# A change to a kernel

A Trainium2 kernel in raw Bass. Each change is traced through the code before it is run; then its result is given, and at the end why.

## The inputs

From the reference program:

~~~python
kernel_name = 'mk_metaformer_d2_conv_nchw128_r4_e8d652'
~~~

The reference program's inputs, by name, type and shape:

~~~text
x: float32 [8, 32, 64, 64]
L0_conv_w1_real: float32 [32, 32, 32, 32]
L0_conv_w1_imag: float32 [32, 32, 32, 32]
L0_conv_w2_real: float32 [32, 32, 32, 32]
L0_conv_w2_imag: float32 [32, 32, 32, 32]
L0_ffn_gate_w: float32 [16, 32]
L0_ffn_gate_b: float32 [16]
L0_ffn_weight1: float32 [16, 33, 128]
L0_ffn_weight2: float32 [16, 129, 32]
L1_conv_w_d: float32 [32, 32, 9]
L1_conv_b_d: float32 [32]
L1_conv_w_u: float32 [32, 32, 9]
L1_conv_b_u: float32 [32]
L1_conv_w_r: float32 [32, 32, 9]
L1_conv_b_r: float32 [32]
L1_conv_w_l: float32 [32, 32, 9]
L1_conv_b_l: float32 [32]
L1_ffn_gate_w: float32 [16, 32]
L1_ffn_gate_b: float32 [16]
L1_ffn_weight1: float32 [16, 33, 128]
L1_ffn_weight2: float32 [16, 129, 32]
~~~

## The kernel

This version passes the check below. Parts that the changes do not touch are left out, as marked.

~~~python
from contextlib import ExitStack
import numpy as np
import concourse.bass as bass
from concourse import mybir
B, C, H, W = 8, 32, 64, 64
P = 128
BL, BH = P // C, B * C // P
TOK = H * W
KY = W // 2
NE, NHID = 16, 128
Q = 4
HO = H // Q
TAPS = 9
NT = TOK // P
BANK = 512
NW = 4
WRUN = W // NW
HB, MO = B // 2, P // 2
KYC = 4
NCH = KY // KYC
X8 = H // 2 // Q
WCOLS = 2 * X8 * KYC * 2 * C
NF = BH * TOK
LN_C_EPS, LN_T_EPS = (1e-6, 1e-6), 1e-5
MASKED = -3.0e38
F32 = mybir.dt.float32
BF16 = mybir.dt.bfloat16
ALU = mybir.AluOpType
ACT = mybir.ActivationFunctionType
AX_X = mybir.AxisListType.X
def build_kernel(nc, x_in, dft, wspec, conv_w, conv_b, gate_w, gate_b, w1, w2, b2, own, out):
    with ExitStack() as ctx:
        def sb(name, shape, dt=F32):
            return ctx.enter_context(nc.sbuf_tensor(name, shape, dt))
        def sem(name):
            return ctx.enter_context(nc.semaphore(name))
        RA, RB, RCD = sb("RA", [P, NF]), sb("RB", [P, NF]), sb("RCD", [P, 2 * NF])
        RC, RD = RCD[:, 0:NF], RCD[:, NF:2 * NF]
        RE = sb("RE", [P, 3 * WCOLS])
        PS = ctx.enter_context(nc.psum_tensor("PS", [P, 8, BANK], F32))
        dft_sb = sb("dft_sb", [P, 6, P])
        centre, ident, fwd_w, fwd_h, inv_h, inv_w = (dft_sb[:, i, :] for i in range(6))
        own_sb = sb("own_sb", [P, B])
        conv_sb = sb("conv_sb", [P, 4, 3, P])
        convb_sb, negb_sb = sb("convb_sb", [P, 4]), sb("negb_sb", [P, 4])
        gate_sb = sb("gate_sb", [P, 2, BL * NE])
        proj = sb("proj", [P, 2, P + BL * NE])
        gateb_sb = sb("gateb_sb", [P, 2])
        w1_sb = sb("w1_sb", [C + 1, NE, NHID])
        w2_sb, b2_sb = sb("w2_sb", [P, 2, NE, C]), sb("b2_sb", [C, 2, NE])
        eps_sb = sb("eps_sb", [P, 2])
        sums, std, rstd = sb("sums", [P, 256]), sb("std", [P, 256]), sb("rstd", [P, 256])
        cand, top8 = sb("cand", [P, 4 * 8]), sb("top8", [P, 8])
        negmax, expsum, rsum = sb("negmax", [P, 1]), sb("expsum", [P, 1]), sb("rsum", [P, 1])
        ones = sb("ones", [1, C])
        rs_row, rs_rep = sb("rs_row", [1, P]), sb("rs_rep", [C, P])
        pooled = sb("pooled", [C + 1, B, NE])
        hid = sb("hid", [P, NE, B])
        eout = sb("eout", [C, B, NE])
        espread = sb("espread", [P, B, C])
        warm = sb("warm", [P, P], BF16)
        s_x = [sem(f"x_loaded{i}") for i in range(8)]
        s_dft, s_par = sem("dft_loaded"), sem("params_loaded")
# ... lines 64 to 67 left out
        s_gp, s_gpc = sem("gate_projected"), sem("gate_copied")
# ... lines 69 to 85 left out
        s_rt, s_rr = sem("rsum_turned"), sem("rsum_row_copied")
        s_rb, s_rp = sem("rsum_spread"), sem("rsum_rep_copied")
        s_pl, s_pc = sem("pooled_full"), sem("pooled_copied")
        s_h, s_g = sem("hidden_full"), sem("gelu_done")
        s_o, s_ob = sem("experts_full"), sem("experts_biased")
        s_ot, s_os = sem("experts_turned"), sem("experts_spread")
        s_sc, s_ad = sem("scatter_full"), sem("scatter_added")
        s_ff, s_fd = sem("follower_full"), sem("follower_drained")
        s_st, s_cv = sem("state_ready"), sem("conv_ready")
        s_row, s_arc, s_pad = sem("row_fetched"), sem("row_archived"), sem("state_zeroed")
        s_ph = [sem(f"columns_in{j}") for j in range(Q)]
        s_php = [sem(f"columns_in_pool{j}") for j in range(Q)]
        s_co = [sem(f"conv_out{i}") for i in range(NW)]
        s_cop = sem("conv_out_pool")
        s_x3, s_x3d, s_out = sem("conv_added_pool"), sem("conv_added_dve"), sem("stored")
        N_SET, N_PAR = 5, 7
        def blk(region, n):
            return region[:, n * P:(n + 1) * P]
        def banks(b0, nb):
            return PS[:, b0:b0 + nb, :].rearrange("p k c -> p (k c)")
        XB = RB[:, :].rearrange("p (s x z r q b) -> p s x z r q b", s=2, x=X8, z=2 * KYC, r=2, q=Q)
        Z = RCD[:, :].rearrange("p (c x w n) -> p c x w n", c=NCH, x=X8, w=2)
        V = RA[:, :].rearrange("p (c x a r n) -> p c x a r n", c=NCH, x=X8, a=2, r=2)
        V_of_b = RA[:, :].rearrange("p (c m b) -> p c m b", c=NCH, b=B)
        WR = RE[:, :].rearrange("p (s a x y n) -> p s a x y n", s=3, a=2, x=X8, y=KYC)
        imtmp = RE[:, 0:2 * 1024].rearrange("p (s n) -> p s n", s=2)
        square = RE[:, 2 * WCOLS:3 * WCOLS].rearrange("p (s n) -> p s n", s=2)
        LT = RD[:, 0:TOK].rearrange("p (t h n) -> p t h n", h=BH, t=NT)
        L = (RB[:, 0:TOK], RC[:, 0:TOK])
        L2, E = RD[:, 0:TOK], RD[:, TOK:2 * TOK]
        WTOK = RE[:, 0:WCOLS].rearrange("p (t n) -> p t n", t=NT)
        XW = RD.rearrange("p (i b o v) -> p i b o v", i=Q, b=B, o=HO)
        XV = RE[:, 0:NF].rearrange("p (j b o v) -> p j b o v", j=Q, b=B, o=HO)
        XF = RB[:, :].rearrange("p (v j b o) -> p (v j) b o", v=HO, j=Q, b=B)
        CO = RD.rearrange("p (k i w t o) -> p k i w t o", k=NW, i=Q, w=WRUN, t=BH)
        X3 = RA[:, :].rearrange("p (k t i w o) -> p k t i w o", k=NW, t=BH, i=Q, w=WRUN)
        state = RE[:, 2 * WCOLS + 3072:2 * WCOLS + 3072 + 4 * B * (HO + 2)].rearrange(
            "p (s b v) -> p s b v", s=4, b=B)
        rowb = RE[:, NF:NF + 4 * P].rearrange("p (s b v) -> p s b v", s=4, b=B)
        def by_run(ap, k):
            return ap.rearrange("p (o i w) -> p i w o", o=HO, i=Q)[:, :, W - WRUN * (k + 1):W - WRUN * k, :]
        G_T1 = 0
        G_LT = (8, 12)
        LN0, EX0 = (0, 16), (8, 24)
        POOL_GROUPS = (1, 3, 5)
        LNS, EXS = (0, 13), (8, 21)
        def slot(j):
            return banks(2 * (j % 4), 2)
        def wait_drained(eng, j):
            eng.wait_ge(s_da, j // 2 + 1)
            if j >= 1:
                eng.wait_ge(s_dd, (j + 1) // 2)
        def wait_one_drained(eng, j):
            eng.wait_ge(s_dd if j % 2 else s_da, j // 2 + 1)
        def turn_slot(g):
            return banks(2 * (g % 2), 2)
        def dft_slot(g):
            return banks(4 + 2 * (g % 2), 2)
        def f1_pairs(g, i):
            o = RC.rearrange("p (t k r h) -> p t h r k", t=BH, k=KY, r=2)[:, g // 4, 16 * (g % 4):16 * (g % 4) + 16]
            return [(o, i.rearrange("p (h r k) -> p h r k", r=2, k=KY))]
        def t1_pairs(j):
            g = j - G_T1
            return [(RA[:, 1024 * g:1024 * g + 1024], slot(j))]
        def xb_pairs(c, first):
            pairs = []
            for bl in (first, first + 1):
# ... lines 153 to 158 left out
        def z_bank(c, k):
            return RCD[:, 2048 * c + BANK * k:2048 * c + BANK * (k + 1)]
        def t2_pairs(c):
            pairs = []
            for bh in range(BH):
                o = RB[:, :].rearrange("p (t k b o) -> p t b k o", t=BH, k=KY, b=BL)[:, bh, :, KYC * c:KYC * c + KYC]
                i = turn_slot(c)[:, BANK * bh:BANK * (bh + 1)].rearrange("p (b y o) -> p b y o", b=BL, y=KYC)
                pairs.append((o, i))
            return pairs
        def if2_pairs(g):
            o = RD.rearrange("p (t h r k) -> p t k r h", t=BH, h=H, r=2)[:, g % 2, 8 * (g // 2):8 * (g // 2) + 8]
            return [(o, dft_slot(g).rearrange("p (k r h) -> p k r h", k=8, r=2))]
        def t3_pairs(g):
            return [(RB[:, 1024 * g:1024 * g + 1024], turn_slot(g))]
        def xw_pairs(g, i):
            i = i.rearrange("p (b o i v) -> p i b o v", b=BL, o=4, i=Q)
            return [(XW[:, k, :, 4 * (g % 4):4 * (g % 4) + 4, :].rearrange("p (b t) o v -> p t b o v", t=BH)[:, g // 4],
                     i[:, k]) for k in range(Q)]
        FED = (5, 9)
        def ln_slot(g):
            return banks(2 * (g % 4), 2)
        def lt_pair(l, j):
            g = j - G_LT[l]
            if l == 0:
                return L[0][:, 1024 * g:1024 * g + 1024], slot(j)
            return by_run(L[1], g), slot(j).rearrange("p (i w o) -> p i w o", i=Q, w=WRUN)
        def part(x, l, g):
            if l == 0:
                return x[:, 1024 * g:1024 * g + 1024]
            return x.rearrange("p (h w) -> p h w", w=W)[:, :, W - WRUN * (g + 1):W - WRUN * g]
        CW = (E, RC[:, TOK:2 * TOK])
        def centred(l, g):
            return RB[:, 1024 * (7 - g):1024 * (8 - g)] if l else RA[:, 1024 * g:1024 * g + 1024]
        def row_count(s, t):
            return 127 * (s // 2) + 63 * (s % 2) + t + 1
        def half_count(s, t, h):
            return 2 * row_count(s, t) - 1 + h
        def state_slot(s, u):
            return (u + 3 * (s % 2)) % 4
        def conv_bank(u, h):
            return PS[:, 2 * h + u % 2, 0:HB * HO].rearrange("p (b v) -> p b v", b=HB)
        def row_at(image, s, q, u):
            if s % 2:
                q, u = HO - 1 - q, Q - 1 - u
            if image is XF:
                return XF[:, bass.ds(Q * q + u, 1)].rearrange("p a b o -> p (a b) o")
            qs = bass.ds(q, 1)
            if image is XW:
                return XW[:, u, :, qs, :].rearrange("p b o v -> p b (o v)")
            return XV[:, u, :, :, qs].rearrange("p b o v -> p b (o v)")
        SRC, DST = (XW, XW, XV, XF), (XW, XW, XF, XF)
        MOVED = (5, 5, 4, 2)
        def on_pool(n, m):
            return m == 3 or (m == 2 and n % 2 == 0)
        def wait_columns(eng, j):
            share = sum(on_pool(j, i) for i in range(Q))
            eng.wait_ge(s_ph[j], 16 * (Q * len(MOVED) - share))
            eng.wait_ge(s_php[j], 16 * share)
        def move_rows(eng, n, mine, sems):
            o1 = HO - sum(MOVED[:n])
            o0 = o1 - MOVED[n]
            eng.wait_ge(s_arc, 63 + 63 - Q * o0)
            for j in range(Q):
                for i in range(Q):
                    if mine(j, i):
                        eng.dma_start(XV[C * i:C * i + C, j, :, o0:o1, :],
                                      XW[C * j:C * j + C, i, :, o0:o1, :]).then_inc(sems[j], 16)
        def move_columns(eng, v0, v1, mine, done):
            k = NW - 1 - v0 // (HO // NW)
            w0 = Q * v0 % WRUN
            eng.wait_ge(s_arc, 3 * 63 + 63 - Q * v0)
            for i in range(Q):
                for bl in range(BL):
                    if mine(i, bl):
                        eng.dma_start(CO[C * bl:C * bl + C, k, i, w0:w0 + Q * (v1 - v0)],
                                      XF[C * i:C * i + C, Q * v0:Q * v1, BH * bl:BH * bl + BH, :]
                                      ).then_inc(done, 16)
        def add_conv(eng, k, bh, done):
            eng.tensor_tensor(X3[:, k, bh], CO[:, k, :, :, bh], by_run(RC[:, TOK * bh:TOK * (bh + 1)], k),
                              ALU.add).then_inc(done, 1)
        block = ctx.enter_context(nc.Block())
        @block.sync
        def _(sp):
            for g in range(8):
                sp.dma_start(RA[:, 1024 * g:1024 * g + 1024], x_in[:, 1024 * g:1024 * g + 1024]).then_inc(s_x[g], 16)
            for c in range(2):
                sp.dma_start(RE[:, WCOLS * c:WCOLS * (c + 1)], wspec[c]).then_inc(s_wc[c], 16)
            for o, i in ((conv_sb, conv_w), (convb_sb, conv_b), (gate_sb, gate_w), (gateb_sb, gate_b),
                         (w2_sb, w2), (b2_sb, b2), (own_sb, own)):
                sp.dma_start(o[:], i).then_inc(s_par, 16)
            sp.dma_start(w1_sb[:], w1[0]).then_inc(s_w1[0], 16)
            for c in range(2, NCH):
                if c == 2:
                    sp.wait_ge(s_sum, 8)
                else:
                    sp.wait_ge(s_mix, 4 * (c - 2))
                sp.dma_start(RE[:, WCOLS * (c % 3):WCOLS * (c % 3 + 1)], wspec[c]).then_inc(s_wc[c % 3], 16)
            sp.wait_ge(s_t0, NCH)
            sp.wait_ge(s_t1, NCH)
            sp.dma_start(RC, x_in).then_inc(s_xr, 16)
            sp.wait_ge(s_h, 1)
            sp.dma_start(w1_sb[:], w1[1]).then_inc(s_w1[1], 16)
            for n in range(len(MOVED)):
                move_rows(sp, n, lambda j, i: n < len(MOVED) - 1 or not on_pool(j, i), s_ph)
            for k in range(3):
                move_columns(sp, 12 - 4 * k, 16 - 4 * k, lambda i, bl: True, s_co[k])
            move_columns(sp, 2, 4, lambda i, bl: True, s_co[3])
            move_columns(sp, 0, 2, lambda i, bl: not on_pool(i, bl), s_co[3])
            for i in range(2 * NW):
                halves = out.rearrange("p (k t a n) -> p k a t n", k=NW, t=BH, a=2)
                done = RA[:, :].rearrange("p (k t a n) -> p k a t n", k=NW, t=BH, a=2)
                sp.wait_ge(s_ad, 16 + 2 * (i + 1))
                sp.dma_start(halves[:, i // 2, i % 2], done[:, i // 2, i % 2]).then_inc(s_out, 16)
            sp.wait_ge(s_out, 16 * 2 * NW)
        @block.gpsimd
        def _(pool):
            pool.memset(RB[:, :], 0.0).then_inc(s_zero, 1)
            def squares(l):
                for g in POOL_GROUPS:
                    pool.wait_ge(s_xc, 8 * l + g + 1)
                    pool.wait_ge(s_sum, EX0[l] + g - 1)
                    xc = centred(l, g)
                    pool.tensor_tensor(square[:, 1, 0:1024], xc, xc, ALU.mult).then_inc(s_sqp, 1)
            squares(0)
            pool.memset(state, 0.0).then_inc(s_pad, 1)
            move_rows(pool, len(MOVED) - 1, on_pool, s_php)
            for k in range(NW - 1):
                pool.wait_ge(s_co[k], 16 * Q * BL)
                for bh in range(BH):
                    add_conv(pool, k, bh, s_x3)
            move_columns(pool, 0, 2, on_pool, s_cop)
            squares(1)
        @block.tensor
        def _(pe):
            def group(j, ins, rhs):
                for n, lhs in enumerate(ins):
                    if rhs is None:
                        m = pe.transpose(blk(slot(j), n), lhs, ident)
                    else:
                        m = pe.matmul(blk(slot(j), n), lhs, rhs, start=True, stop=True)
                m.then_inc(s_full, 1)
            def centre_group(ln, g):
                if ln == 0:
                    pe.wait_ge(s_x[g], 16)
                else:
                    pe.wait_ge(s_ad, 2 * g + 2 if g < 2 else 16)
                if g >= 4:
                    pe.wait_ge(s_fd, 8 * ln + g - 3)
                for n in range(8):
                    if ln == 0:
# ... lines 309 to 314 left out
            def norm_tokens(ln, follow):
                def follower(g):
                    pe.wait_ge(s_nrm, 8 * ln + g + 1)
                    follow(g).then_inc(s_ff, 1)
                if ln == 1:
                    follower(0)
                for g in range(2 * ln, 4):
                    centre_group(ln, g)
                for g in range(ln, 8):
                    follower(g)
                    if 1 <= g < 5:
                        centre_group(ln, g + 3)
            def keep_warm(bank, n):
                for _ in range(n):
                    pe.matmul(PS[:, bank, 0:P], warm[:, :], warm[:, :], start=True, stop=True)
# ... lines 330 to 332 left out
            def dft_w(g):
                for n in range(8):
                    m = pe.matmul(blk(ln_slot(g), n), blk(RD, 8 * g + n), fwd_w, start=True, stop=True)
                return m
            norm_tokens(0, dft_w)
            pe.wait_ge(s_fd, 8)
            pe.wait_ge(s_par, 16 * N_PAR)
            for l in range(2):
                m = pe.matmul(PS[:, 6 + l, 0:BL * NE], centre, gate_sb[:, l, :], start=True, stop=True)
            m.then_inc(s_gp, 1)
            for g in range(8):
                if g == 3:
                    pe.wait_ge(s_gpc, 1)
                if g >= 4:
                    wait_one_drained(pe, G_T1 + g - 4)
# ... lines 348 to 361 left out
            def mix(c):
# ... lines 363 to 365 left out
                for k in range(4):
                    if c >= 1:
                        pe.wait_ge(s_md if k < 2 else s_ma, 2 * (c - 1) + k % 2 + 1)
                    for n in range(8):
                        x, y = divmod(8 * k + n, KYC)
# ... lines 371 to 383 left out
            for c in range(NCH):
                if c == 0:
                    pe.wait_ge(s_xbd, NCH)
                    pe.wait_ge(s_xba, NCH)
                pe.wait_ge(s_md, 2 * NCH if c else 2)
                pe.wait_ge(s_ma, 2 * NCH if c else 2)
                for w, full, read in ((1, s_t1, s_tmp), (0, s_t0, s_comb)):
                    if c >= 2:
# ... lines 392 to 396 left out
            def turn(g, ins):
                for n, lhs in enumerate(ins):
                    m = pe.transpose(blk(turn_slot(g), n), lhs, ident)
                m.then_inc(s_tf, 1)
            def turn_spectrum(c):
                pe.wait_ge(s_comb, max(c + 1, NCH - 1))
                if c >= 2:
                    pe.wait_ge(s_td, c - 1)
                turn(c, [V_of_b[:, c, :, b] for b in range(B)])
            def dft_h(g):
                pe.wait_ge(s_td, 2 * (g // 2) + 2)
                if g >= 2:
                    pe.wait_ge(s_dr, g - 1)
                for n in range(8):
                    m = pe.matmul(blk(dft_slot(g), n), blk(RB, KY * (g % 2) + 8 * (g // 2) + n), inv_h,
                                  start=True, stop=True)
                m.then_inc(s_df, 1)
# ... lines 414 to 422 left out
            def turn_image(g):
                if g == 0:
                    pe.wait_ge(s_dr, 7)
                if g == 4:
                    pe.wait_ge(s_dr, 8)
                pe.wait_ge(s_td, 8 + max(g - 1, 0))
                turn(g, [blk(RD, 8 * g + n) for n in range(8)])
            def dft_w_back(g):
                pe.wait_ge(s_td, 8 + g + 1)
                if g < 2:
                    pe.wait_ge(s_dr, 7 + g)
                else:
                    pe.wait_ge(s_res, g - 1)
                for n in range(8):
                    m = pe.matmul(blk(dft_slot(g), n), blk(RB, 8 * g + n), inv_w, start=True, stop=True)
                m.then_inc(s_if1, 1)
            turn_image(0)
            turn_image(1)
            for g in range(8):
                dft_w_back(g)
                if g + 2 < 8:
                    turn_image(g + 2)
            def experts(l):
                if l == 0:
                    pe.wait_ge(s_gpc, 3)
                    pe.wait_ge(s_res, 6)
                    keep_warm(0, 16)
                    pe.wait_ge(s_res, 8)
                if l == 1:
                    pe.wait_ge(s_st, half_count(3, H - 1, 1))
                for g in range(8):
                    if l == 1:
                        if g < 6:
                            pe.wait_ge(s_x3, 2 * (g // 2) + 2)
                        else:
                            pe.wait_ge(s_x3d, g - 5)
                    if g >= 2:
                        pe.wait_ge(s_xc, 8 * l + g - 1)
                    for n in range(8):
                        t, bh = 8 * (g // 2) + n, g % 2
                        src = blk(RC, bh * NT + t) if l == 0 else blk(RA, 8 * g + n)
                        m = pe.matmul(PS[:, 4 * (g % 2) + n // 2, 192 * (n % 2):192 * (n % 2) + 192], src,
                                      proj[:, l, :], start=True, stop=True)
                    m.then_inc(s_pr, 1)
                for g in range(4):
# ... lines 468 to 473 left out
                pe.wait_ge(s_rs, l + 1)
                pe.transpose(PS[0:1, 6, 0:P], rsum[:, :], ident).then_inc(s_rt, 1)
                def pool_tokens(g):
                    pe.wait_ge(s_wtd, 4 * l + g + 1)
# ... lines 478 to 486 left out
                for g in range(4):
                    pe.wait_ge(s_ord if l else s_msk, g + 1)
                    if g >= 2:
                        pe.wait_ge(s_wtd, 4 * l + g - 1)
# ... lines 491 to 495 left out
                    if g == 1:
                        pe.wait_ge(s_rr, l + 1)
                        pe.matmul(PS[0:C, 7, 0:P], ones[:, :], rs_row[:, :], start=True, stop=True).then_inc(s_rb, 1)
                    if g >= 1:
                        pool_tokens(g - 1)
# ... lines 501 to 521 left out
                for k in range(16):
                    if k >= 4:
                        pe.wait_ge(s_ad, 16 * l + k - 3)
                    if l == 0:
                        bh, ch = divmod(k, 8)
                    else:
                        ch, bh = divmod(k, 2)
                    rhs = CW[l][:, ch * BANK:(ch + 1) * BANK]
                    pe.matmul(PS[:, 4 + k % 4, :], espread[:, BL * bh:BL * bh + BL, :].rearrange("p b o -> p (b o)"), rhs,
                              start=True, stop=True).then_inc(s_sc, 1)
                    if l == 0 and k in FED:
                        centre_group(1, FED.index(k))
            experts(0)
            def turn_rows(g):
                for n in range(8):
                    bl, hb = divmod(n, 2)
                    m = pe.transpose(blk(ln_slot(g), n), blk(RA, 8 * g + BL * hb + bl), ident)
                return m
            norm_tokens(1, turn_rows)
            pe.wait_ge(s_fd, 16)
            pe.wait_ge(s_pad, 1)
            for s in range(4):
                def step(q, u):
                    for h in range(2):
                        pe.wait_ge(s_st, half_count(s, Q * q + u - 1, h))
                        for d in range(3):
                            prev = state[:, state_slot(s, u - 1), HB * h:HB * (h + 1), d:d + HO]
                            for o in range(2):
                                m = pe.matmul(conv_bank(u, h)[MO * o:MO * (o + 1)],
                                              conv_sb[:, s, d, MO * o:MO * (o + 1)], prev,
                                              start=(d == 0), stop=(d == 2))
                        m.then_inc(s_cv, 1)
                for u in range(1, Q):
                    step(0, u)
                with pe.Fori(1, HO) as q:
                    for u in range(Q):
                        step(q, u)
            experts(1)
        @block.scalar
        def _(act):
            act.dma_start(dft_sb[:], dft).then_inc(s_dft, 16)
            def root(n, first, width, eps):
                act.wait_ge(s_sum, n + 1)
                act.activation(std[:, first:first + width], sums[:, first:first + width], ACT.Sqrt, bias=eps,
                               scale=1.0 / C).then_inc(s_std, 1)
            def norm_tokens(ln, pairs):
                def drain_follower(g):
                    act.wait_ge(s_ff, 8 * ln + g + 1)
                    for o, i in pairs(g, ln_slot(g)):
                        m = act.copy(o, i)
                    m.then_inc(s_fd, 1)
                for g in range(8):
                    if g == 4 - 2 * ln:
                        drain_follower(0)
                    if g >= 4:
                        drain_follower(g - 3)
                    act.wait_ge(s_cen, 8 * ln + g + 1)
                    if LN0[ln] + g >= 2:
                        act.wait_ge(s_sum, LN0[ln] + g - 1)
                    act.activation(square[:, g % 2, 0:1024], ln_slot(g), ACT.Square).then_inc(s_sq, 1)
                    if ln == 1 and g < 2:
                        root(LN0[1] + g, 32 * g, 32, eps_sb[:, 0:1])
                    elif g >= 1 + 2 * ln:
                        root(LN0[ln] + g - 1, 32 * (g - 1), 32, eps_sb[:, 0:1])
                root(LN0[ln] + 7, 224, 32, eps_sb[:, 0:1])
                for g in range(5, 8):
                    drain_follower(g)
            def drain(j, pairs):
                act.wait_ge(s_full, j + 1)
                for o, i in pairs(j):
                    m = act.copy(o, i)
                m.then_inc(s_da, 1)
# ... lines 594 to 607 left out
            for c in range(NCH):
                if c + 1 < NCH:
                    spread(c + 1)
                for k in (2, 3):
                    act.wait_ge(s_mix, 4 * c + k + 1)
                    act.copy(z_bank(c, k), PS[:, 4 + k, :]).then_inc(s_ma, 1)
            for c in range(NCH):
                act.wait_ge(s_t1, c + 1)
                if c >= 2:
                    act.wait_ge(s_comb, c - 1)
                act.copy(imtmp[:, c % 2, :], banks(4 * (c % 2) + 2, 2)).then_inc(s_tmp, 1)
            for first, pairs in ((0, t2_pairs), (8, t3_pairs)):
                for g in range(8):
                    act.wait_ge(s_tf, first + g + 1)
                    for o, i in pairs(g):
                        m = act.copy(o, i)
                    m.then_inc(s_td, 1)
            def experts(l):
                for g in range(8):
                    act.wait_ge(s_pr, 8 * l + g + 1)
                    xc = PS[:, 4 * (g % 2):4 * (g % 2) + 4, 0:384].rearrange("p k (j n) -> p k j n", j=2)[:, :, :, 0:P]
                    t0, bh = 8 * (g // 2), g % 2
                    raw = PS[:, 4 * (g % 2):4 * (g % 2) + 4, 0:384].rearrange("p k (j n) -> p k j n", j=2)[:, :, :, P:]
                    act.copy(LT[:, t0:t0 + 8, bh, :].rearrange("p (k j) n -> p k j n", j=2), raw)
                    if g not in POOL_GROUPS:
                        act.wait_ge(s_sum, EX0[l] + g - 1)
                        act.activation(square[:, g % 2, 0:1024].rearrange("p (k j n) -> p k j n", k=4, j=2), xc,
                                       ACT.Square).then_inc(s_sq, 1)
                    act.copy(centred(l, g).rearrange("p (k j n) -> p k j n", k=4, j=2), xc).then_inc(s_xc, 1)
                    if g >= 1:
                        root(EX0[l] + g - 1, 32 * (g - 1), 32, eps_sb[:, 1:2])
                root(EX0[l] + 7, 224, 32, eps_sb[:, 1:2])
                for j in range(G_LT[l], G_LT[l] + 4):
                    act.wait_ge(s_full, j + 1)
                    o, i = lt_pair(l, j)
                    act.activation(o, i, ACT.Identity, bias=gateb_sb[:, l:l + 1]).then_inc(s_ld, 1)
                act.wait_ge(s_nm, l + 1)
                act.activation(E, L[l], ACT.Exp, bias=negmax[:, :], accum_out=expsum[:, :]).then_inc(s_exp, 1)
                if l == 1:
                    for k in range(NW):
                        act.wait_ge(s_msk, 4 + k + 1)
                        act.copy(CW[1][:, 1024 * k:1024 * k + 1024].rearrange("p (i w o) -> p i w o", i=Q, w=WRUN),
                                 by_run(E, k)).then_inc(s_ord, 1)
                act.wait_ge(s_rt, l + 1)
                act.copy(rs_row[:, :], PS[0:1, 6, 0:P]).then_inc(s_rr, 1)
                act.wait_ge(s_rb, l + 1)
                act.copy(rs_rep[:, :], PS[0:C, 7, 0:P]).then_inc(s_rp, 1)
                act.wait_ge(s_h, l + 1)
                act.activation(hid[:, :, :].rearrange("p e b -> p (e b)"), PS[:, 6, 0:P], ACT.Gelu).then_inc(s_g, 1)
            act.wait_ge(s_par, 16 * N_PAR)
            experts(0)
            norm_tokens(1, xw_pairs)
            for s in range(4):
                def fetch(s, q, u):
                    act.activation(rowb[:, u], row_at(SRC[s], s, q, u), ACT.Identity,
                                   bias=convb_sb[:, s:s + 1]).then_inc(s_row, 1)
                def archive(q, u):
                    act.copy(row_at(DST[s], s, q, u), state[:, state_slot(s, u), :, 1:1 + HO]).then_inc(s_arc, 1)
                def step(q, u):
                    act.wait_ge(s_st, half_count(s, Q * q + u, 1))
                    fetch(s, q + (u + 2) // Q, (u + 2) % Q)
                    archive(q, u)
                def last(u):
                    act.wait_ge(s_st, half_count(s, H - Q + u, 1))
                    archive(HO - 1, u)
                if s == 0:
                    act.wait_ge(s_fd, 16)
                    fetch(s, 0, 1)
                    fetch(s, 0, 2)
                elif s == 2:
                    wait_columns(act, 0)
                    act.copy(XF[:, 0], XV[:, 0, :, :, 0])
                    for u in (1, 2):
                        wait_columns(act, u)
                        fetch(s, 0, u)
                    wait_columns(act, 3)
                for u in range(1, Q):
                    step(0, u)
                with act.Fori(1, HO - 1) as q:
                    for u in range(Q):
                        step(q, u)
                step(HO - 1, 0)
                step(HO - 1, 1)
                last(2)
                if s % 2 == 0:
                    act.wait_ge(s_arc, 63 * s + 62)
                    fetch(s + 1, 0, 1)
                last(3)
                if s % 2 == 0:
                    fetch(s + 1, 0, 2)
            experts(1)
        @block.vector
        def _(dve):
            dve.memset(eps_sb[:, 0:1], LN_C_EPS[0]).then_inc(s_set, 1)
            dve.memset(eps_sb[:, 1:2], LN_T_EPS).then_inc(s_set, 1)
            dve.memset(ones[:, :], 1.0).then_inc(s_set, 1)
            dve.memset(pooled[C:C + 1, :, :], 1.0).then_inc(s_set, 1)
            dve.memset(warm[:, :], 0.0).then_inc(s_set, 1)
            def norm_tokens(ln):
                def total(g):
                    dve.wait_ge(s_sq, LNS[ln] + g + 1)
                    dve.tensor_reduce(sums[:, 32 * g:32 * g + 32],
                                      square[:, g % 2, 0:1024].rearrange("p (a c) -> p a c", c=C), AX_X,
                                      ALU.add).then_inc(s_sum, 1)
                def norm(g):
                    r = rstd[:, 32 * g:32 * g + 32]
                    dve.wait_ge(s_std, LN0[ln] + g + 1)
                    dve.reciprocal(r, std[:, 32 * g:32 * g + 32]).then_inc(s_rec, 1)
                    dve.wait_ge(s_rec, LN0[ln] + g + 1)
                    if ln == 0:
                        m = dve.tensor_tensor(RD[:, 1024 * g:1024 * g + 1024].rearrange("p (a c) -> p a c", c=C),
                                              ln_slot(g).rearrange("p (a c) -> p a c", c=C),
                                              r.unsqueeze(2).to_broadcast([P, 32, C]), ALU.mult)
                    else:
                        for hb in range(2):
                            k = slice(BANK * hb, BANK * (hb + 1))
                            m = dve.tensor_tensor(
                                RA[:, 1024 * g:1024 * g + 1024][:, k].rearrange("p (b j c) -> p j b c", b=BL, j=Q),
                                ln_slot(g)[:, k].rearrange("p (j b c) -> p j b c", b=BL, j=Q),
                                r[:, 16 * hb:16 * hb + 16].rearrange("p (j b) -> p j b", b=BL).unsqueeze(3)
                                .to_broadcast([P, Q, BL, C]), ALU.mult)
                    m.then_inc(s_nrm, 1)
                def add_experts(first, last):
                    for k in range(first, last):
                        x2 = RC[:, BANK * k:BANK * (k + 1)]
                        dve.wait_ge(s_sc, k + 1)
                        dve.tensor_tensor(x2, PS[:, 4 + k % 4, :], x2, ALU.add).then_inc(s_ad, 1)
                if ln == 0:
                    total(0)
                    total(1)
                    norm(0)
                    total(2)
                    norm(1)
                    total(3)
                    norm(2)
                else:
                    add_experts(0, FED[0] + 1)
                    total(0)
                    add_experts(FED[0] + 1, FED[1] + 1)
                    norm(0)
                    total(1)
                    add_experts(FED[1] + 1, 16)
                    norm(1)
                    total(2)
                    total(3)
                    norm(2)
                for g in range(3, 8):
                    if g < 7:
                        total(g + 1)
                    norm(g)
            def drain(j, pairs):
                dve.wait_ge(s_full, j + 1)
                for o, i in pairs(j):
                    m = dve.tensor_copy(o, i)
                m.then_inc(s_dd, 1)
            norm_tokens(0)
            dve.wait_ge(s_gp, 1)
            dve.tensor_copy(proj[:, :, P:], PS[:, 6:8, 0:BL * NE]).then_inc(s_gpc, 1)
            for j in range(G_T1 + 1, G_T1 + 8, 2):
                drain(j, t1_pairs)
# ... lines 768 to 774 left out
                    m = dve.tensor_copy(o, i)
                m.then_inc(s_xbd, 1)
            spread(0)
            for c in range(NCH):
                if c + 1 < NCH:
                    spread(c + 1)
                for k in (0, 1):
                    dve.wait_ge(s_mix, 4 * c + k + 1)
                    dve.tensor_copy(z_bank(c, k), PS[:, 4 + k, :]).then_inc(s_md, 1)
            dve.tensor_scalar(negb_sb[:, :], convb_sb[:, :], -1.0, None, ALU.mult).then_inc(s_gpc, 1)
            dve.tensor_copy(proj[:, :, 0:P], centre.unsqueeze(1).to_broadcast([P, 2, P])).then_inc(s_gpc, 1)
            for c in range(NCH):
                dve.wait_ge(s_t0, c + 1)
                dve.wait_ge(s_tmp, c + 1)
                by_re = banks(4 * (c % 2), 2).rearrange("p (x a r n) -> p x a r n", x=X8, a=2, r=2)
                by_im = imtmp[:, c % 2, :].rearrange("p (x a r n) -> p x a r n", x=X8, a=2, r=2)
                dve.tensor_tensor(V[:, c, :, :, 0, :], by_re[:, :, :, 0, :], by_im[:, :, :, 1, :], ALU.subtract)
                dve.tensor_tensor(V[:, c, :, :, 1, :], by_re[:, :, :, 1, :], by_im[:, :, :, 0, :],
                                  ALU.add).then_inc(s_comb, 1)
# ... lines 794 to 803 left out
            def experts(l):
                def total(g):
                    if g in POOL_GROUPS:
                        dve.wait_ge(s_sqp, 3 * l + g // 2 + 1)
                    else:
                        dve.wait_ge(s_sq, EXS[l] + (g + 1) // 2 + 1)
                    dve.tensor_reduce(sums[:, 32 * g:32 * g + 32],
                                      square[:, g % 2, 0:1024].rearrange("p (a c) -> p a c", c=C), AX_X,
                                      ALU.add).then_inc(s_sum, 1)
                def scale(g):
# ... lines 814 to 819 left out
                    lt = LT[:, t0:t0 + 8, bh, :].rearrange("p t (b e) -> p t b e", e=NE)
                    dve.tensor_tensor(lt, lt, r.unsqueeze(3).to_broadcast([P, 8, BL, NE]), ALU.mult).then_inc(s_lg, 1)
                total(0)
                if l == 1:
# ... lines 824 to 838 left out
                dve.wait_ge(s_mx, l + 1)
                dve.tensor_scalar(negmax[:, :], top8[:, 0:1], -1.0, None, ALU.mult).then_inc(s_nm, 1)
                dve.match_replace(L2, top8[:, :], L[l], MASKED).then_inc(s_rep, 1)
                dve.wait_ge(s_exp, l + 1)
                dve.reciprocal(rsum[:, :], expsum[:, :]).then_inc(s_rs, 1)
                dve.wait_ge(s_rep, l + 1)
                def mask(g):
                    left, chosen = (part(x, l, g) for x in (L2, E))
                    dve.scalar_tensor_tensor(out=chosen, in0=left, scalar=MASKED / 2, in1=chosen,
                                             op0=ALU.is_le, op1=ALU.mult).then_inc(s_msk, 1)
                def weigh(g):
                    dve.wait_ge(s_wt, 4 * l + g + 1)
                    dve.tensor_tensor(WTOK[:, 8 * g:8 * g + 8, :].rearrange("p t (b e) -> p (t b) e", e=NE),
                                      banks(2 * (g % 2), 2).rearrange("p (a e) -> p a e", e=NE),
                                      rstd[:, 64 * g:64 * g + 64].unsqueeze(2).to_broadcast([P, 64, NE]),
                                      ALU.mult).then_inc(s_wtd, 1)
                mask(0)
                mask(1)
# ... lines 857 to 875 left out
                dve.tensor_tensor(eout[:, :, :].rearrange("p b e -> p e b"),
                                  PS[0:C, 7, 0:P].rearrange("p (e b) -> p e b", b=B),
                                  b2_sb[:, l, :].unsqueeze(2).to_broadcast([C, NE, B]), ALU.add).then_inc(s_ob, 1)
                dve.wait_ge(s_ot, l + 1)
                dve.scalar_tensor_tensor(out=espread[:, :, :],
                                         in0=PS[:, 4, 0:C].unsqueeze(1).to_broadcast([P, B, C]),
                                         scalar=rsum[:, :], in1=own_sb[:, :].unsqueeze(2).to_broadcast([P, B, C]),
                                         op0=ALU.mult, op1=ALU.mult).then_inc(s_os, 1)
                if l == 1:
                    for k in range(16):
                        dve.wait_ge(s_sc, 16 + k + 1)
                        run, half, bh = k // 4, k // 2 % 2, k % 2
                        x4 = RA[:, 2048 * run + 1024 * bh + BANK * half:2048 * run + 1024 * bh + BANK * (half + 1)]
                        dve.tensor_tensor(x4, PS[:, 4 + k % 4, :], x4, ALU.add).then_inc(s_ad, 1)
            experts(0)
            norm_tokens(1)
            for s in range(4):
                if s % 2 == 0:
                    if s == 0:
                        dve.wait_ge(s_pad, 1)
                        dve.wait_ge(s_fd, 16)
                    else:
                        wait_columns(dve, 0)
                    for h in range(2):
                        k = slice(HB * h, HB * (h + 1))
                        dve.tensor_copy(state[:, 0, k, 1:1 + HO], row_at(SRC[s], s, 0, 0)[:, k, :]).then_inc(s_st, 1)
                def step(q, u):
                    dve.wait_ge(s_row, 63 * s + Q * q + u)
                    for h in range(2):
                        k = slice(HB * h, HB * (h + 1))
                        dve.wait_ge(s_cv, 2 * (63 * s + Q * q + u - 1) + h + 1)
                        dve.scalar_tensor_tensor(out=state[:, state_slot(s, u), k, 1:1 + HO], in0=conv_bank(u, h),
                                                 scalar=negb_sb[:, s:s + 1], in1=rowb[:, u, k],
                                                 op0=ALU.max, op1=ALU.add).then_inc(s_st, 1)
                for u in range(1, Q):
                    step(0, u)
                with dve.Fori(1, HO) as q:
                    for u in range(Q):
                        step(q, u)
            experts(1)
def dft_tables():
    f = np.float64
    centre = np.eye(P, dtype=f) - np.kron(np.eye(BL), np.full((C, C), 1.0 / C))
    w, ky = np.arange(W), np.arange(KY)
    a = 2 * np.pi * np.outer(w, ky) / W
    fwd_w = np.kron(np.eye(2), np.concatenate([np.cos(a), -np.sin(a)], 1) / W)
    h, kx = np.arange(H), np.arange(H)
    a = 2 * np.pi * np.outer(h, kx) / H
    c, s = np.cos(a), np.sin(a)
    full = np.array([[c, -s], [s, c]]) / H
    fwd_h = full.transpose(0, 2, 3, 1).reshape(2, H, 2, Q, X8, 2)
    fwd_h = fwd_h.transpose(0, 1, 2, 3, 5, 4).reshape(P, P)
    inv = np.array([[c, s], [-s, c]])
    inv_h = inv.transpose(3, 0, 1, 2).reshape(2, Q, X8, 2, 2, H)
    inv_h = inv_h.transpose(2, 0, 3, 1, 4, 5).reshape(P, P)
    a = 2 * np.pi * np.outer(ky, w) / W
    twice = np.where(ky == 0, 1.0, 2.0)[:, None]
    inv_w = np.kron(np.eye(2), np.concatenate([twice * np.cos(a), -twice * np.sin(a)], 0))
    return np.ascontiguousarray(np.stack([centre, np.eye(P), fwd_w, fwd_h, inv_h, inv_w], 1).astype(np.float32))
def banded(w):
    m = np.zeros((Q, C, 3, Q, C), w.dtype)
    for d in range(3):
        for i in range(Q):
            for j in range(Q):
                k = Q * (d - 1) + i - j + TAPS // 2
                if 0 <= k < TAPS:
                    m[i, :, d, j, :] = w[:, :, k].T
    return m.reshape(P, 3, P)
def kernel(**inputs):
# ... lines 945 to 951 left out
    conv_b = np.stack([np.tile(a[f"L1_conv_b_{s}"], Q) for s in "durl"], 1)
# ... lines 953 to 956 left out
    gate_b = np.stack([np.tile(a[f"L{l}_ffn_gate_b"], B) for l in range(2)], 1)
# ... lines 958 to 965 left out
    args = [nc.dram_tensor(k, v.shape, F32, kind="ExternalInput").ap() for k, v in arrays.items()]
    args.append(nc.dram_tensor("out", (P, NF), F32, kind="ExternalOutput").ap())
# ... lines 968 to 973 left out
~~~

## The check

Each version is built for the chip and then run in the instruction-level simulator with its race detector on. The run must end, and the outputs must be finite and agree with the reference within bounds. A version can fail by a data race, a semaphore race, a deadlock, NaN or inf, wrong values, a read of memory that it has not written, or a refusal by the build. The simulator fills memory that was never written with NaN and refuses most reads of bytes that still belong to an earlier tile.

## Change 1, to the kernel above

~~~diff
--- before.py
+++ after.py
@@ -15,7 +15,10 @@
 BANK = 512
 NW = 4
 WRUN = W // NW
-HB, MO = B // 2, P // 2
+MO = P // 2
+CHAINS = ((0, 3), (3, 6), (6, 8))
+OC = P // 4
+SEEDS = ((0, 2), (2, 3))
 KYC = 4
 NCH = KY // KYC
 X8 = H // 2 // Q
@@ -42,7 +45,7 @@
         centre, ident, fwd_w, fwd_h, inv_h, inv_w = (dft_sb[:, i, :] for i in range(6))
         own_sb = sb("own_sb", [P, B])
         conv_sb = sb("conv_sb", [P, 4, 3, P])
-        convb_sb, negb_sb = sb("convb_sb", [P, 4]), sb("negb_sb", [P, 4])
+        convb_sb = sb("convb_sb", [P, 4])
         gate_sb = sb("gate_sb", [P, 2, BL * NE])
         proj = sb("proj", [P, 2, P + BL * NE])
         gateb_sb = sb("gateb_sb", [P, 2])
@@ -92,7 +95,8 @@
         s_sc, s_ad = sem("scatter_full"), sem("scatter_added")
         s_ff, s_fd = sem("follower_full"), sem("follower_drained")
         s_st, s_cv = sem("state_ready"), sem("conv_ready")
-        s_row, s_arc, s_pad = sem("row_fetched"), sem("row_archived"), sem("state_zeroed")
+        s_seed, s_arc, s_pad = sem("bias_in_bank"), sem("row_archived"), sem("state_zeroed")
+        s_bits, s_arl = sem("banks_written"), sem("last_rows_archived")
         s_ph = [sem(f"columns_in{j}") for j in range(Q)]
         s_php = [sem(f"columns_in_pool{j}") for j in range(Q)]
         s_co = [sem(f"conv_out{i}") for i in range(NW)]
@@ -121,7 +125,6 @@
         X3 = RA[:, :].rearrange("p (k t i w o) -> p k t i w o", k=NW, t=BH, i=Q, w=WRUN)
         state = RE[:, 2 * WCOLS + 3072:2 * WCOLS + 3072 + 4 * B * (HO + 2)].rearrange(
             "p (s b v) -> p s b v", s=4, b=B)
-        rowb = RE[:, NF:NF + 4 * P].rearrange("p (s b v) -> p s b v", s=4, b=B)
         def by_run(ap, k):
             return ap.rearrange("p (o i w) -> p i w o", o=HO, i=Q)[:, :, W - WRUN * (k + 1):W - WRUN * k, :]
         G_T1 = 0
@@ -191,21 +194,28 @@
             return RB[:, 1024 * (7 - g):1024 * (8 - g)] if l else RA[:, 1024 * g:1024 * g + 1024]
         def row_count(s, t):
             return 127 * (s // 2) + 63 * (s % 2) + t + 1
-        def half_count(s, t, h):
-            return 2 * row_count(s, t) - 1 + h
+        def state_count(s, t, c):
+            return len(CHAINS) * (row_count(s, t) - 1) + c + 1
+        def seed_of(c):
+            return next(i for i, (c0, c1) in enumerate(SEEDS) if c0 <= c < c1)
         def state_slot(s, u):
             return (u + 3 * (s % 2)) % 4
-        def conv_bank(u, h):
-            return PS[:, 2 * h + u % 2, 0:HB * HO].rearrange("p (b v) -> p b v", b=HB)
+        def conv_bank(s, u, c):
+            b0, b1 = CHAINS[c]
+            c0, c1 = SEEDS[seed_of(c)]
+            bank = 2 * c0 + (s + u + 1) % 2 * (c1 - c0) + c - c0
+            return PS[:, bank, 0:(b1 - b0) * HO].rearrange("p (b v) -> p b v", v=HO)
+        def archive_row(eng, s, q, u):
+            eng.wait_ge(s_st, state_count(s, Q * q + u, len(CHAINS) - 1))
+            return row_at(DST[s], s, q, u), state[:, state_slot(s, u), :, 1:1 + HO]
         def row_at(image, s, q, u):
             if s % 2:
                 q, u = HO - 1 - q, Q - 1 - u
             if image is XF:
-                return XF[:, bass.ds(Q * q + u, 1)].rearrange("p a b o -> p (a b) o")
-            qs = bass.ds(q, 1)
+                return XF[:, Q * q + u]
             if image is XW:
-                return XW[:, u, :, qs, :].rearrange("p b o v -> p b (o v)")
-            return XV[:, u, :, :, qs].rearrange("p b o v -> p b (o v)")
+                return XW[:, u, :, q, :]
+            return XV[:, u, :, :, q]
         SRC, DST = (XW, XW, XV, XF), (XW, XW, XF, XF)
         MOVED = (5, 5, 4, 2)
         def on_pool(n, m):
@@ -226,7 +236,7 @@
         def move_columns(eng, v0, v1, mine, done):
             k = NW - 1 - v0 // (HO // NW)
             w0 = Q * v0 % WRUN
-            eng.wait_ge(s_arc, 3 * 63 + 63 - Q * v0)
+            eng.wait_ge(s_arl, 63 - Q * v0)
             for i in range(Q):
                 for bl in range(BL):
                     if mine(i, bl):
@@ -281,7 +291,16 @@
                     pool.tensor_tensor(square[:, 1, 0:1024], xc, xc, ALU.mult).then_inc(s_sqp, 1)
             squares(0)
             pool.memset(state, 0.0).then_inc(s_pad, 1)
-            move_rows(pool, len(MOVED) - 1, on_pool, s_php)
+            def archive(s, q, u):
+                o, i = archive_row(pool, s, q, u)
+                pool.tensor_copy(o, i).then_inc(s_arc, 1)
+            for s in range(3):
+                if s == 2:
+                    move_rows(pool, len(MOVED) - 1, on_pool, s_php)
+                    wait_columns(pool, 0)
+                    pool.tensor_copy(XF[:, 0], XV[:, 0, :, :, 0])
+                for r in range(1, H):
+                    archive(s, r // Q, r % Q)
             for k in range(NW - 1):
                 pool.wait_ge(s_co[k], 16 * Q * BL)
                 for bh in range(BH):
@@ -444,12 +463,12 @@
                     turn_image(g + 2)
             def experts(l):
                 if l == 0:
-                    pe.wait_ge(s_gpc, 3)
+                    pe.wait_ge(s_gpc, 2)
                     pe.wait_ge(s_res, 6)
                     keep_warm(0, 16)
                     pe.wait_ge(s_res, 8)
                 if l == 1:
-                    pe.wait_ge(s_st, half_count(3, H - 1, 1))
+                    pe.wait_ge(s_st, state_count(3, H - 1, len(CHAINS) - 1))
                 for g in range(8):
                     if l == 1:
                         if g < 6:
@@ -540,16 +559,20 @@
             norm_tokens(1, turn_rows)
             pe.wait_ge(s_fd, 16)
             pe.wait_ge(s_pad, 1)
+            for bank in range(2 * len(CHAINS)):
+                m = pe.matmul(PS[:, bank, 0:P], warm[:, :], warm[:, :], start=True, stop=True)
+            m.then_inc(s_bits, 1)
             for s in range(4):
                 def step(q, u):
-                    for h in range(2):
-                        pe.wait_ge(s_st, half_count(s, Q * q + u - 1, h))
+                    for c, (b0, b1) in enumerate(CHAINS):
+                        if c == SEEDS[seed_of(c)][0]:
+                            pe.wait_ge(s_seed, len(SEEDS) * (63 * s + Q * q + u - 1) + seed_of(c) + 1)
+                        pe.wait_ge(s_st, state_count(s, Q * q + u - 1, c))
                         for d in range(3):
-                            prev = state[:, state_slot(s, u - 1), HB * h:HB * (h + 1), d:d + HO]
-                            for o in range(2):
-                                m = pe.matmul(conv_bank(u, h)[MO * o:MO * (o + 1)],
-                                              conv_sb[:, s, d, MO * o:MO * (o + 1)], prev,
-                                              start=(d == 0), stop=(d == 2))
+                            prev = state[:, state_slot(s, u - 1), b0:b1, d:d + HO]
+                            for o in range(0, P, OC):
+                                m = pe.matmul(conv_bank(s, u, c)[o:o + OC], conv_sb[:, s, d, o:o + OC], prev,
+                                              start=False, stop=(d == 2), skip_group_check=True)
                         m.then_inc(s_cv, 1)
                 for u in range(1, Q):
                     step(0, u)
@@ -657,44 +680,27 @@
             act.wait_ge(s_par, 16 * N_PAR)
             experts(0)
             norm_tokens(1, xw_pairs)
+            def seed(s, u, i):
+                c0, c1 = SEEDS[i]
+                n = (CHAINS[c0][1] - CHAINS[c0][0]) * HO
+                first = 2 * c0 + (s + u + 1) % 2 * (c1 - c0)
+                banks_of = PS[:, first:first + c1 - c0, 0:n]
+                act.copy(banks_of, convb_sb[:, s:s + 1].unsqueeze(2).to_broadcast([P, c1 - c0, n])).then_inc(s_seed, 1)
+            act.wait_ge(s_bits, 1)
+            for u in (1, 2):
+                for i in range(len(SEEDS)):
+                    seed(0, u, i)
             for s in range(4):
-                def fetch(s, q, u):
-                    act.activation(rowb[:, u], row_at(SRC[s], s, q, u), ACT.Identity,
-                                   bias=convb_sb[:, s:s + 1]).then_inc(s_row, 1)
-                def archive(q, u):
-                    act.copy(row_at(DST[s], s, q, u), state[:, state_slot(s, u), :, 1:1 + HO]).then_inc(s_arc, 1)
-                def step(q, u):
-                    act.wait_ge(s_st, half_count(s, Q * q + u, 1))
-                    fetch(s, q + (u + 2) // Q, (u + 2) % Q)
-                    archive(q, u)
-                def last(u):
-                    act.wait_ge(s_st, half_count(s, H - Q + u, 1))
-                    archive(HO - 1, u)
-                if s == 0:
-                    act.wait_ge(s_fd, 16)
-                    fetch(s, 0, 1)
-                    fetch(s, 0, 2)
-                elif s == 2:
-                    wait_columns(act, 0)
-                    act.copy(XF[:, 0], XV[:, 0, :, :, 0])
-                    for u in (1, 2):
-                        wait_columns(act, u)
-                        fetch(s, 0, u)
-                    wait_columns(act, 3)
-                for u in range(1, Q):
-                    step(0, u)
-                with act.Fori(1, HO - 1) as q:
-                    for u in range(Q):
-                        step(q, u)
-                step(HO - 1, 0)
-                step(HO - 1, 1)
-                last(2)
-                if s % 2 == 0:
-                    act.wait_ge(s_arc, 63 * s + 62)
-                    fetch(s + 1, 0, 1)
-                last(3)
-                if s % 2 == 0:
-                    fetch(s + 1, 0, 2)
+                def step(q, u, after):
+                    if after < 4:
+                        for i, (c0, c1) in enumerate(SEEDS):
+                            act.wait_ge(s_st, state_count(s, Q * q + u, c1 - 1))
+                            seed(after, u if after == s else u - 1, i)
+                    if s == 3:
+                        o, i = archive_row(act, s, q, u)
+                        act.copy(o, i).then_inc(s_arl, 1)
+                for r in range(1, H):
+                    step(r // Q, r % Q, s if r < H - 2 else s + 1)
             experts(1)
         @block.vector
         def _(dve):
@@ -781,7 +787,6 @@
                 for k in (0, 1):
                     dve.wait_ge(s_mix, 4 * c + k + 1)
                     dve.tensor_copy(z_bank(c, k), PS[:, 4 + k, :]).then_inc(s_md, 1)
-            dve.tensor_scalar(negb_sb[:, :], convb_sb[:, :], -1.0, None, ALU.mult).then_inc(s_gpc, 1)
             dve.tensor_copy(proj[:, :, 0:P], centre.unsqueeze(1).to_broadcast([P, 2, P])).then_inc(s_gpc, 1)
             for c in range(NCH):
                 dve.wait_ge(s_t0, c + 1)
@@ -896,22 +901,25 @@
                         dve.wait_ge(s_fd, 16)
                     else:
                         wait_columns(dve, 0)
-                    for h in range(2):
-                        k = slice(HB * h, HB * (h + 1))
-                        dve.tensor_copy(state[:, 0, k, 1:1 + HO], row_at(SRC[s], s, 0, 0)[:, k, :]).then_inc(s_st, 1)
+                    for b0, b1 in CHAINS:
+                        dve.tensor_copy(state[:, 0, b0:b1, 1:1 + HO], row_at(SRC[s], s, 0, 0)[:, b0:b1, :]).then_inc(s_st, 1)
+                else:
+                    dve.wait_ge(s_arc, 63 * (s - 1) + 62)
                 def step(q, u):
-                    dve.wait_ge(s_row, 63 * s + Q * q + u)
-                    for h in range(2):
-                        k = slice(HB * h, HB * (h + 1))
-                        dve.wait_ge(s_cv, 2 * (63 * s + Q * q + u - 1) + h + 1)
-                        dve.scalar_tensor_tensor(out=state[:, state_slot(s, u), k, 1:1 + HO], in0=conv_bank(u, h),
-                                                 scalar=negb_sb[:, s:s + 1], in1=rowb[:, u, k],
+                    r = Q * q + u
+                    if s == 3 and r > Q:
+                        dve.wait_ge(s_arl, r - Q)
+                    elif 63 * s + r > Q:
+                        dve.wait_ge(s_arc, 63 * s + r - Q)
+                    for c, (b0, b1) in enumerate(CHAINS):
+                        dve.wait_ge(s_cv, len(CHAINS) * (63 * s + Q * q + u - 1) + c + 1)
+                        dve.scalar_tensor_tensor(out=state[:, state_slot(s, u), b0:b1, 1:1 + HO], in0=conv_bank(s, u, c),
+                                                 scalar=0.0, in1=row_at(SRC[s], s, q, u)[:, b0:b1, :],
                                                  op0=ALU.max, op1=ALU.add).then_inc(s_st, 1)
-                for u in range(1, Q):
-                    step(0, u)
-                with dve.Fori(1, HO) as q:
-                    for u in range(Q):
-                        step(q, u)
+                for r in range(1, H):
+                    if s == 2 and r < Q:
+                        wait_columns(dve, r)
+                    step(r // Q, r % Q)
             experts(1)
 def dft_tables():
     f = np.float64
~~~

### Trace

1. Hunks in order.
   - Constants: `HB` goes; `CHAINS`, `OC=32` and `SEEDS` arrive.
   - `negb_sb` and `rowb` go.
   - Semaphores: `s_row` goes; `s_seed`, `s_bits` and `s_arl` arrive.
   - Helpers: `state_count`, `conv_bank(s,u,c)`, `archive_row`, and `row_at` with plain indices.
   - `move_columns` waits on `s_arl`.
   - Pool takes the archives of s=0..2, the `XF[:, 0]` copy, and a later `move_rows`.
   - PE: `s_gpc` target 2, six warm matmuls, three chains with `start=False`.
   - Act: seeds PSUM with the bias, archives s=3.
   - DVE: `negb` op gone, three chains, rows unrolled, source row read in place.

2. Bank map. Parity is (s+u+1)%2. Chains 0 and 1 take banks 0,1 or 2,3; chain 2 takes 4 or 5. Row (0,1) has parity 0 and (0,2) parity 1. (0,63), u=3, has 0; (1,1) has 1. (1,63) has 1; (2,1) has 0. Parity alternates across every scan boundary. Widths are 48, 48 and 32 columns.

3. Do the seeds survive the first accumulating matmul? The Trainium skill's PSUM page says ScalarE writes leave the written bits alone, and that a matmul without the first flag adds where the bit is set and overwrites where it is clear. The six `warm` matmuls use `start=True` on banks 0..5, columns 0:128, all 128 partitions, so the bits of columns 0:48 become set. No later `start=True` touches those banks until `experts(1)`. Hence every d=0 matmul adds to the bias, d=1 and d=2 add further, and the next seed overwrites the data with bits still set. Bias accumulation is sound.

4. Are the warm matmuls themselves safe? They follow `pe.wait_ge(s_fd, 16)`, so the act drains of all ln slots are finished, and each follower followed `s_nrm`, so DVE reads are finished too. `warm` was memset at the start and already feeds `keep_warm`. Act seeds only after `act.wait_ge(s_bits, 1)`, attached to the last matmul; matmuls complete in program order.

5. Seed counts. Before the loop: (0,1) gives 1,2 and (0,2) gives 3,4. PE for row (s,r) waits 2*(63s+r-1)+1 before chain 0 and +2 before chain 2. Row (0,1): 1 and 2. Row (0,3): 5 and 6, made by act at r=1. At r=62 `after=s+1`, u-1=1, which is row (s+1,1): parity (s+3)%2 equals row 62's (s+3)%2. At r=63 it is row (s+1,2), u=2, parity (s+4)%2, equal to row 63's. For s=3 nothing is seeded at 62 and 63, and the total is 504, the last wait. Chain 1 has no own seed wait, but chain 0's covers both banks.

6. Can a seed meet a bank in use? Act waits `state_count(s, r, c1 - 1)`: for i=0, chain 1 of row r, so DVE has read both banks; for i=1, chain 2. PE and DVE may meanwhile be in row r+1, on opposite-parity banks, or DVE in row r's chain 2 on bank 4/5 while act writes 0..3. Different banks throughout.

7. State counts. row_count(0,0)=1, so the initial copies give 1,2,3. (0,63) gives 190..192; (1,0) is the same row. (1,1) starts at 193. (2,0) has row_count 128, hence 382..384, after 381 from (1,63). (3,63) ends at 762. `s_cv` for (s,r,c) is 3*(63s+r-1)+c+1, and PE adds one per chain. Only DVE feeds `s_st`, only PE `s_cv`. PE's `Fori` expressions are of the same linear form as the old `half_count`.

8. Within a scan, state slots are reused after four rows. DVE at (s,r) waits `s_arc` ≥ 63s+r-4; pool gives 63s+r for each archive. (0,5) waits 1, and slot 1 held row 1. (1,1) writes slot 0, held by (0,60), and waits 60. (1,4) writes slot 3, held by (0,63), and waits 63. (3,4) waits 189, row (2,63). (3,5) waits `s_arl` 1. (2,0) goes to slot 0, held by (1,61): `wait_columns(dve, 0)` implies `s_arc` 126 through the n=3 moves. PE's older reads are finished before the `s_cv` DVE waits for. Rows (0,0) and (2,0) have no archive; in slot 0 they are read only by PE.

9. Does DVE read a source row before it is final, or after it is overwritten? In s=0 row r of XW is read after `s_fd` 16, and pool overwrites it only after chain 2 of row r. In s=1 row r reads image row 63-r; r=1 needs archive (0,62), and DVE waits 62. In s=2 XV columns are guarded by `wait_columns(dve, r)` for r=0..3, each covering all blocks. In s=3 the wait is 188, row (2,62).

10. `XF[:, 0]` is copied by pool with no increment of its own. Its next reader is (3,63). Pool's later archives carry `s_arc`. The GPSIMD page says consecutive Pool instructions are not a barrier between cores, yet each core does its share in order and completion needs all eight cores, so a later archive's completion covers the copy.

11. Deadlock on pool? Archives of s=0 and 1 come first and make 126; then its `move_rows` waits 126. SP's moves wait 82, 102, 118 and 126, all supplied by then. `wait_columns(pool, 0)` needs SP's and pool's DMAs, both issued. Archives (2,r) follow DVE, which waits only four rows back. Act's s=3 archives need no pool work beyond 189. No cycle forms.

12. `move_columns`: v0=12 waits `s_arl` 15, image rows 48..62 from r=1..15. Image row 63 comes from pool's (2,63), `s_arc` 189, which DVE waited for at (3,4). v0=2 waits 55, v0=0 waits 63. CO overwrites XW in RD: DVE's and the move DMAs' XW reads precede through `s_st`.

13. `s_gpc`: DVE now increments after the gate copy and after the centre copy, total 2, matching the wait. Arithmetic: max(conv+b,0)+x equals the old max(conv,-b)+(x+b). `convb_sb` is guarded by act's `s_par` wait.

14. Legality. Act's seed writes fp32 [P,2,48] or [P,1,32] to PSUM from a zero-step SBUF read. DVE has one PSUM and one SBUF input, both from partition 0. Pool touches only SBUF. Matmul outputs start at 0, 32, 64 and 96, the tile positions the TensorE page names. XV ends at column 8192 of RE, and state spans 11264..11840. Whether the builder accepts `skip_group_check` and PE's larger number of register waits (20 per trip) cannot be read from the code.

15. The left-out lines (experts, pool_tokens and others) are not shown to use `HB`, `half_count` or `negb_sb`; that is unseen. Nothing in the printed lines fails. The riskiest new access is act's PSUM seed under a non-starting matmul, closed by the `warm` matmuls with `s_bits` and by act's wait on `state_count(s, Q * q + u, c1 - 1)`. The forecast is a pass, with a builder refusal as the main residual.

Verdict before the run: it passes the check (chance of passing: 84 in 100).

### Result

The version passed the check. It also gave the right result on a Trainium2 chip.

## Why change 1 passed

A near version failed with a semaphore race:

~~~text
SemaphoreRace: DVE (I-8188) waits for semaphore $179 row_archived >= 189, which can be met by Pool (I-645) (incremented it to 189) and also by Activation (I-5970) (incremented it to 190), Activation (I-5976) (incremented it to 191): on hardware the wait may pass after either.
~~~

From that version to this one:

~~~diff
--- before.py
+++ after.py
@@ -97,5 +97,5 @@
         s_st, s_cv = sem("state_ready"), sem("conv_ready")
         s_seed, s_arc, s_pad = sem("bias_in_bank"), sem("row_archived"), sem("state_zeroed")
-        s_bits = sem("banks_written")
+        s_bits, s_arl = sem("banks_written"), sem("last_rows_archived")
         s_ph = [sem(f"columns_in{j}") for j in range(Q)]
         s_php = [sem(f"columns_in_pool{j}") for j in range(Q)]
@@ -203,5 +203,7 @@
         def conv_bank(s, u, c):
             b0, b1 = CHAINS[c]
-            return PS[:, 2 * c + (s + u + 1) % 2, 0:(b1 - b0) * HO].rearrange("p (b v) -> p b v", v=HO)
+            c0, c1 = SEEDS[seed_of(c)]
+            bank = 2 * c0 + (s + u + 1) % 2 * (c1 - c0) + c - c0
+            return PS[:, bank, 0:(b1 - b0) * HO].rearrange("p (b v) -> p b v", v=HO)
         def archive_row(eng, s, q, u):
             eng.wait_ge(s_st, state_count(s, Q * q + u, len(CHAINS) - 1))
@@ -235,5 +237,5 @@
             k = NW - 1 - v0 // (HO // NW)
             w0 = Q * v0 % WRUN
-            eng.wait_ge(s_arc, 3 * 63 + 63 - Q * v0)
+            eng.wait_ge(s_arl, 63 - Q * v0)
             for i in range(Q):
                 for bl in range(BL):
@@ -682,5 +684,6 @@
                 c0, c1 = SEEDS[i]
                 n = (CHAINS[c0][1] - CHAINS[c0][0]) * HO
-                banks_of = PS[:, 2 * c0 + (s + u + 1) % 2:2 * c1:2, 0:n]
+                first = 2 * c0 + (s + u + 1) % 2 * (c1 - c0)
+                banks_of = PS[:, first:first + c1 - c0, 0:n]
                 act.copy(banks_of, convb_sb[:, s:s + 1].unsqueeze(2).to_broadcast([P, c1 - c0, n])).then_inc(s_seed, 1)
             act.wait_ge(s_bits, 1)
@@ -696,5 +699,5 @@
                     if s == 3:
                         o, i = archive_row(act, s, q, u)
-                        act.copy(o, i).then_inc(s_arc, 1)
+                        act.copy(o, i).then_inc(s_arl, 1)
                 for r in range(1, H):
                     step(r // Q, r % Q, s if r < H - 2 else s + 1)
@@ -904,6 +907,9 @@
                     dve.wait_ge(s_arc, 63 * (s - 1) + 62)
                 def step(q, u):
-                    if 63 * s + Q * q + u > Q:
-                        dve.wait_ge(s_arc, 63 * s + Q * q + u - Q)
+                    r = Q * q + u
+                    if s == 3 and r > Q:
+                        dve.wait_ge(s_arl, r - Q)
+                    elif 63 * s + r > Q:
+                        dve.wait_ge(s_arc, 63 * s + r - Q)
                     for c, (b0, b1) in enumerate(CHAINS):
                         dve.wait_ge(s_cv, len(CHAINS) * (63 * s + Q * q + u - 1) + c + 1)
~~~

The risky place is the handover of archiving from Pool to Activation at the fourth scan. Pool archives rows of s=0..2 and takes `s_arc` to 3*63 = 189. Activation archives s=3.

Row (3,4) writes state slot 3, which held row (2,63). DVE must therefore know that Pool's 189th archive is done, and 63*3+4-4 = 189 is the wait it makes.

In the near version Activation's archives also incremented `s_arc`. DVE had waited for 188 before row (3,1). Activation follows DVE's states for rows (3,1) and (3,2), so its increments could lift 188 to 189 while Pool was still reading slot 3. The message names that pair: Pool to 189, Activation to 190 and 191. Behind it is the rule that an increment which could meet the wait in place of one that it counted must be ordered after the wait or after the increments that the wait counted, and Activation's were ordered after neither.

Here `act.copy(o, i).then_inc(s_arl, 1)` gives Activation its own count. DVE still waits `s_arc` 189 at (3,4), where `r > Q` is false, and turns to `s_arl` from (3,5), starting at 1. `move_columns` waits `63 - Q * v0` on `s_arl`. Each of these two semaphores then has one incrementing engine. The differing bank layout is a separate edit, which the message does not mention. This version gave the right result on a chip; no chip run of the near version is shown.

The trace in hindsight. The forecast was right. Step 8 decided it, giving Pool's count for (3,4) as 189 and `s_arl` 1 for (3,5); step 12 followed the same split to the column moves. Step 7 checked single incrementers for `s_st` and `s_cv`, but no step said outright that one shared archive count would be ambiguous. Step 14's open doubt over `skip_group_check` and 20 register waits is settled: the build accepted them. Step 15 left `experts` and `pool_tokens` unseen, and the pass shows no stale name there.

To carry over. When a change hands the tail of a counted sequence to another engine, check that each awaited semaphore value can be reached only through the increments the waiter needs, and look first at the wait just past the handover.
